# A change to a kernel

A Trainium2 kernel in raw Bass. Each change is traced through the code before it is run; then its result is given, and at the end why.

## The inputs

From the reference program:

~~~python
kernel_name = 'mk_decoder_postln_d1_seqx_r4_195c32'
~~~

The reference program's inputs, by name, type and shape:

~~~text
x: float32 [4, 512, 512]
ctx_1024: float32 [4, 512, 256]
L0_attn_Wq: float32 [512, 512]
L0_attn_Wk: float32 [512, 512]
L0_attn_Wv: float32 [512, 512]
L0_attn_Wo: float32 [512, 512]
L0_attn_lambda_q1: float32 [16]
L0_attn_lambda_k1: float32 [16]
L0_attn_lambda_q2: float32 [16]
L0_attn_lambda_k2: float32 [16]
L0_attn_gamma: float32 [32]
L0_xattn_Wq: float32 [512, 512]
L0_xattn_bq: float32 [512]
L0_xattn_Wk: float32 [256, 512]
L0_xattn_bk: float32 [512]
L0_xattn_Wv: float32 [256, 512]
L0_xattn_bv: float32 [512]
L0_xattn_Wkv_dca: float32 [256, 1024]
L0_xattn_bkv_dca: float32 [1024]
L0_xattn_qn_w: float32 [32]
L0_xattn_qn_b: float32 [32]
L0_xattn_kn_w: float32 [32]
L0_xattn_kn_b: float32 [32]
L0_xattn_kn_dca_w: float32 [32]
L0_xattn_kn_dca_b: float32 [32]
L0_xattn_Wo: float32 [512, 512]
L0_xattn_bo: float32 [512]
L0_ffn_wq_gate: int32 [1408, 512]
L0_ffn_s_gate: float32 [1408]
L0_ffn_wq_up: int32 [1408, 512]
L0_ffn_s_up: float32 [1408]
L0_ffn_wq_down: int32 [512, 1408]
L0_ffn_s_down: float32 [512]
~~~

## The kernel

This version passes the check below. Parts that the changes do not touch are left out, as marked.

~~~python
from contextlib import ExitStack
import concourse.bass as bass
from concourse import mybir
F32 = mybir.dt.float32
F32R = mybir.dt.float32r
I32 = mybir.dt.int32
ALU = mybir.AluOpType
ACT = mybir.ActivationFunctionType
AX_X = mybir.AxisListType.X
ENGINES = [mybir.EngineType.SP, mybir.EngineType.DVE, mybir.EngineType.Activation,
           mybir.EngineType.Pool, mybir.EngineType.PE]
P = 128
B, S, E = 4, 512, 512
# ... lines 14 to 19 left out
TT = S // P
# ... lines 21 to 23 left out
G = P // HW
# ... lines 25 to 27 left out
BATCHES = 2
LOOP_SEMS = 180
DMA = 16
LN_AND_EXP = "natural_log_exp_and_others"
def loop_over_batch(nc, ctx, names, build, batches=1):
    sems = {n: ctx.enter_context(nc.semaphore(n, num=LOOP_SEMS + i)) for i, n in enumerate(names)}
# ... lines 34 to 40 left out
        self.tiles, self.sems = tiles, sems
# ... lines 42 to 50 left out
def three_products(pe, out, weights, moving, first, last):
# ... lines 52 to 54 left out
    return pe.matmul(out, w_lo, m_hi, start=False, stop=last)
def split_weights(nc, ctx, name, sources, width, integers=False, centre=()):
# ... lines 57 to 60 left out
    with ExitStack() as inner:
# ... lines 62 to 69 left out
        with nc.Block() as block:
# ... lines 71 to 88 left out
            def _(dve):
                steps = 0
                for n, (piece, _) in enumerate(sources):
                    dve.wait_ge(raw_in[n % slots], DMA * (n // slots + 1))
                    full = raw[:, n % slots, :]
                    if piece in centre:
# ... lines 95 to 98 left out
                        dve.scalar_tensor_tensor(
                            by_head, mean[:, n % slots, :].unsqueeze(2).broadcast_to([P, width // HW, HW]),
                            -1.0 / HW, by_head, ALU.mult, ALU.add).then_inc(centred, 1)
# ... lines 102 to 111 left out
def self_projections(nc, t, scratch):
    with ExitStack() as ctx:
# ... lines 114 to 119 left out
        products = sb("rope_products", [P, 2, 4, S])
# ... lines 121 to 137 left out
        def build(block, b, sems):
# ... lines 139 to 175 left out
            def _(pool):
                for n in range(len(turns)):
# ... lines 178 to 180 left out
                    pool.tensor_tensor(rotated[:, n % 2, 0:S], products[:, n % 2, 0, :], products[:, n % 2, 1, :],
                                       ALU.subtract)
                    pool.tensor_tensor(rotated[:, n % 2, S:2 * S], products[:, n % 2, 2, :],
                                       products[:, n % 2, 3, :], ALU.add).then_inc(sems["rotated_ready"], 1)
# ... lines 185 to 189 left out
            def _(dve):
# ... lines 191 to 195 left out
                for n, (m, j) in enumerate(turns):
# ... lines 197 to 200 left out
                    dve.tensor_tensor(products[:, n % 2, 0, :], bank.tile(even)[:, :], trig[:, 0, :], ALU.mult)
                    dve.tensor_tensor(products[:, n % 2, 2, :], bank.tile(even)[:, :], trig[:, 1, :],
                                      ALU.mult)
                    dve.wait_ge(bank.full(odd), bank.round(odd) + 1)
                    dve.tensor_tensor(products[:, n % 2, 1, :], bank.tile(odd)[:, :], trig[:, 1, :],
                                      ALU.mult)
                    dve.tensor_tensor(products[:, n % 2, 3, :], bank.tile(odd)[:, :], trig[:, 0, :],
                                      ALU.mult).then_inc(sems["products_ready"], 1)
# ... lines 209 to 228 left out
def attention(nc, t, scratch, kind):
    cross = kind == "cross"
    NHB = H // G if cross else 2 * H // G
    NH = BATCHES * NHB
    RW = HW if cross else HD
    SCALE = float(RW) ** -0.5
    BIAS = 96
    ROWS = BIAS + (4 if cross else 2)
    NK = MAIN if cross else S
    NM = 2 * 16 if cross else 16
    STEPS = NH * TT
    SLOTS, PB = 4, 4
    with ExitStack() as ctx:
        sb = lambda n, shape, dt=F32: ctx.enter_context(nc.sbuf_tensor(f"{kind}_{n}", shape, dt))
        q_stack = sb("q_stack", [P, SLOTS, 4, S], F32R)
        k_stack = sb("k_stack", [P, SLOTS, 4, S], F32R)
        probs = sb("probs", [P, PB, 4, S])
        partial = sb("partial", [P, 2, 4, S])
        NV = TT + cross
        v = sb("v", [P, BATCHES, NV, E])
        ones = sb("ones", [P, HW])
        ident = sb("ident", [P, P])
        head_mean = sb("head_mean", [P, P])
        key_rows = sb("key_rows", [P, S])
        neg_max = sb("neg_max", [P, 2, NM])
        m_hi, m_lo = sb("m_hi", [P, 2, P]), sb("m_lo", [P, 2, P])
        log_sum = sb("log_sum", [P, S])
        inv_sum = sb("inv_sum", [P, S])
        first = sb("first", [P, S])
        out = sb("out", [P, 2, S])
        lam = sb("lam", [P, 4, HD])
        lam_sums = sb("lam_sums", [P, 2])
        lam_work = sb("lam_work", [P, 3, HD])
        neg_lam = sb("neg_lam", [P, 1])
        gamma = sb("gamma", [P, 2])
        diff = sb("diff", [P, 2, S])
        mean_sq = sb("mean_sq", [P, 2, S])
        ps_s = [ctx.enter_context(nc.psum_tensor(f"{kind}_ps_s{n}", [P, S], F32)) for n in range(2)]
        ps_t = [ctx.enter_context(nc.psum_tensor(f"{kind}_ps_t{n}", [P, 2 * S], F32)) for n in range(2)]
        ps_o = ctx.enter_context(nc.psum_tensor(f"{kind}_ps_o", [P, S], F32))
        ps_l = ctx.enter_context(nc.psum_tensor(f"{kind}_ps_l", [P, S], F32))
        sem = lambda n: ctx.enter_context(nc.semaphore(f"{kind}_{n}"))
        const_in, const_set, lam_in, lam_done = sem("const_in"), sem("const_set"), sem("lam_in"), sem("lam_done")
        with nc.Block() as block:
            @block.sync
            def _(sp):
                sp.dma_start(ident[:, :], t["ident"]).then_inc(const_in, DMA)
                sp.dma_start(head_mean[:, :], t["head_mean"]).then_inc(const_in, DMA)
                sp.dma_start(key_rows[BIAS:BIAS + 4, :], t["key_rows"]).then_inc(const_in, DMA)
                if not cross:
                    for n, name in enumerate(("lambda_q1", "lambda_k1", "lambda_q2", "lambda_k2")):
                        sp.dma_start(lam[:, n, :], t[name].partition_broadcast(P)).then_inc(lam_in, DMA)
                    sp.dma_start(gamma[:, 0:1], t["gamma"]).then_inc(lam_in, DMA)
                sp.wait_ge(const_in, 3 * DMA)
            @block.vector
            def _(dve):
                dve.memset(ones[:, :], 1.0)
                dve.memset(q_stack[:, :, :, :].bitcast(F32), 0.0)
                dve.memset(k_stack[:, :, :, :].bitcast(F32), 0.0).then_inc(const_set, 1)
                dve.wait_ge(const_set, 1)
                if cross:
                    dve.wait_ge(const_in, 3 * DMA)
                    for n in range(SLOTS):
                        for u in range(4):
                            dve.tensor_copy(k_stack[BIAS:ROWS, n, u, :], key_rows[BIAS:ROWS, :])
                else:
                    dve.memset(k_stack[BIAS:ROWS, :, :, :].bitcast(F32), 1.0)
                    dve.wait_ge(lam_in, 5 * DMA)
                    for n in range(2):
                        dve.tensor_tensor(lam_work[:, n, :], lam[:, 2 * n, :], lam[:, 2 * n + 1, :],
                                          ALU.mult).then_inc(lam_done, 1)
                    dve.wait_ge(lam_done, 2)
                    dve.tensor_reduce(lam_sums[:, :], lam_work[:, 0:2, :], AX_X, ALU.add).then_inc(lam_done, 1)
                    dve.tensor_scalar(gamma[:, 1:2], gamma[:, 0:1], 1.0 - LAMBDA_INIT, None, ALU.mult)
                    dve.wait_ge(lam_done, 4)
                    dve.scalar_tensor_tensor(neg_lam[:, :], lam_work[:, 2, 1:2], -LAMBDA_INIT, lam_work[:, 2, 0:1],
                                             ALU.add, ALU.subtract)
            @block.scalar
            def _(act):
                if not cross:
                    act.wait_ge(lam_done, 3)
                    act.activation(lam_work[:, 2, 0:2], lam_sums[:, :], ACT.Exp).then_inc(lam_done, 1)
        def early(h):
            return [("scores", h, u, n) for u in range(4) for n in range(TT)]
        SHARE = (0, 6, 9, 12, 16)
        uses = {-1: early(0) + [("maxima", 0)] + early(1) + [("maxima", 1)]}
        for h in range(NH):
            for c in range(TT):
                u = []
                if c == 0 and 2 <= h + 1 < NH:
# ... lines 319 to 325 stand in the diff
        use_at = {key: i for i, key in enumerate(k for st in range(-1, STEPS + 1) for k in uses[st])}
        products = {st: [] for st in range(STEPS + 3)}
# ... lines 328 to 336 stand in the diff
        sum_of = {key: ("dca_sum" if key[0] == "dca" else "sum_first", key[1]) for key in results}
        names = ["v_in0", "v_in1", *(f"{n}{i}" for n in ("stack_in", "bias_in") for i in range(SLOTS)),
                 "scores_ready", "scores_read", "turned_hi", "shifted_ready",
                 "exp_done", "added", "products_done", "log_done", "inverse_done", "output_read",
                 "diff_done", "squares_done", "rms_log", "rms_done", "out_done",
                 "out_stored0", "out_stored1"]
        NOUTB = NHB if cross else NHB // 2
        NOUT = BATCHES * NOUTB
        assert BATCHES == 2
        NB = 4 if cross else 2
        def build(block, b, sems):
            stack_in = [sems[f"stack_in{n}"] for n in range(SLOTS)]
            bias_in = [sems[f"bias_in{n}"] for n in range(SLOTS)]
            out_stored = [sems[f"out_stored{n}"] for n in range(2)]
            def scratch_of(name, batch):
                rest = " ".join("defg"[:len(scratch[name].shape) - 1])
                return scratch[name].rearrange(f"(i j) {rest} -> i j {rest}", j=BATCHES)[bass.ds(b, 1), batch]
            @block.sync
            def _(sp):
                def gather(h):
                    if h >= SLOTS:
                        sp.wait_ge(sems["shifted_ready"], 2 * TT * (h - SLOTS + 1))
                    batch, hb = divmod(h, NHB)
                    for m, stack, kinds in (("q", q_stack, (0, 0, 1)), ("k", k_stack, (0, 1, 0))):
                        for term, part in enumerate(kinds):
                            if cross:
                                src = scratch_of("c" + m, batch)[:, part, hb]
                            else:
                                r0 = (hb % 4) * 4 * HD
                                src = scratch_of(m, batch)[:, part, hb // 4, r0:r0 + 4 * HD]
                            sp.dma_start(stack[term * RW:(term + 1) * RW, h % SLOTS, :, :].bitcast(F32),
                                         src.rearrange("a (c r) n -> r (a c) n", c=4)
                                         ).then_inc(stack_in[h % SLOTS], DMA)
                def bias(h):
                    sp.wait_ge(sems["scores_read"], use_at["maxima", h] + 1)
                    for n in range(NB):
                        part = (m_hi, m_lo)[n % 2]
                        sp.dma_start(
                            q_stack[BIAS + n:BIAS + n + 1, h % SLOTS, :, :].bitcast(F32)
                            .rearrange("a u (t n) -> a (u t) n", t=TT),
                            part[16 * (n // 2):16 * (n // 2) + 16, h % 2, :]).then_inc(bias_in[h % SLOTS], DMA)
                def store(g):
                    sp.wait_ge(sems["out_done"], g + 1)
                    batch, gb = divmod(g, NOUTB)
                    sp.dma_start(scratch_of("ctx" if cross else "attn", batch)[:, gb]
                                 .rearrange("a p n -> p (a n)"), out[:, g % 2, :]).then_inc(out_stored[g % 2], DMA)
                gather(0)
                gather(1)
                for batch in range(BATCHES):
                    sp.dma_start(v[:, batch, :, :].rearrange("p t n -> p (t n)"),
                                 scratch_of("cv" if cross else "v", batch).rearrange("a p n -> p (a n)")
                                 ).then_inc(sems[f"v_in{batch}"], DMA)
                gather(2)
                bias(0)
                gather(3)
                bias(1)
                for h in range(NH):
                    if h + SLOTS < NH:
# ... lines 395 to 401 stand in the diff
                store(NOUT - 1)
                for n in range(2):
                    sp.wait_ge(out_stored[n], DMA * ((NOUT + 1 - n) // 2))
            @block.tensor
            def _(pe):
                def run(key):
                    i = use_at[key]
                    if i >= 2:
                        pe.wait_ge(sems["scores_read"], i - 1)
                    bank = ps_s[i % 2]
                    if key[0] == "scores":
                        _, h, u, n = key
                        if u == 0 and n == 0:
                            pe.wait_ge(stack_in[h % SLOTS], 6 * DMA * (h // SLOTS + 1))
                        pe.matmul(bank[:, :], q_stack[0:BIAS, h % SLOTS, u, n * P:(n + 1) * P],
                                  k_stack[0:BIAS, h % SLOTS, u, :], start=True, stop=True
                                  ).then_inc(sems["scores_ready"], 1)
                    elif key[0] == "maxima":
                        pe.wait_ge(sems["scores_read"], use_at["scores", key[1], 3, TT - 1] + 1)
                        pe.transpose(bank[0:NM, 0:P], neg_max[:, key[1] % 2, :], ident[:, :]
                                     ).then_inc(sems["scores_ready"], 1)
                    else:
                        pe.wait_ge(sems["squares_done"], key[1] + 1)
                        pe.matmul(bank[:, :], head_mean[:, :], mean_sq[:, 0, :], start=True, stop=True
                                  ).then_inc(sems["scores_ready"], 1)
                def shifted(st, pair):
                    h, c = divmod(st, TT)
                    if c == 0 and pair == 0:
                        pe.wait_ge(bias_in[h % SLOTS], NB * DMA * (h // SLOTS + 1))
                    e = 2 * st + pair
                    if e >= 2:
                        pe.wait_ge(sems["exp_done"], e - 1)
                    for i in range(2):
                        mm = pe.matmul(ps_t[pair][:, i * S:(i + 1) * S],
                                       k_stack[0:ROWS, h % SLOTS, 2 * pair + i, c * P:(c + 1) * P],
                                       q_stack[0:ROWS, h % SLOTS, 2 * pair + i, :], start=True, stop=True)
                    mm.then_inc(sems["shifted_ready"], 1)
                def product(key):
                    kind_of, h = key[:2]
                    batch, hb = divmod(h, NHB)
                    c = key[2] if kind_of == "pv" else TT - 1
                    sums = kind_of in ("sum_last", "sum_first", "dca_sum")
                    begins = kind_of in ("sum_last", "dca_sum", "dca") or kind_of == "pv" and c == 0
                    ends = kind_of in ("sum_first", "dca_sum", "dca") or kind_of == "pv" and c == TT - 1
                    if kind_of == "sum_first":
                        pe.wait_ge(sems["added"], 4 * (h + 1))
                        moving = partial[:, h % 2]
                    else:
                        pe.wait_ge(sems["exp_done"], 2 * (TT * h + c + 1))
                        moving = probs[:, (TT * h + c) % PB]
                    if kind_of == "pv" and hb == 0 and c == 0:
                        pe.wait_ge(sems[f"v_in{batch}"], DMA)
                    if begins:
                        former = result_at[("dca", h) if kind_of in ("dca", "dca_sum") else ("pv", h, TT - 1)]
                        if former:
                            pe.wait_ge(sems["log_done" if sums else "output_read"], former)
                    for u in range(4):
                        rows = slice(HW * u, HW * (u + 1))
                        if sums:
                            w = ones[:, :]
                            if cross and kind_of != "sum_first":
                                w = last_keys[:, 1 if kind_of == "dca_sum" else 0, :]
                        else:
                            head = 4 * hb + u if cross else G * (hb // 2) + u
                            w = v[:, batch, TT if kind_of == "dca" else c, head * HW:(head + 1) * HW]
                        mm = pe.matmul((ps_l if sums else ps_o)[rows, :], w, moving[:, u, :], start=begins, stop=ends)
                    mm.then_inc(sems["products_done"], 1)
                for key in uses[-1]:
                    run(key)
                for st in range(STEPS + 3):
                    early_ones = list(uses[st]) if st < STEPS else []
                    others = ([("shifted", pair) for pair in range(2)] if st < STEPS else []) + products[st]
                    for n, key in enumerate(others):
                        if key[0] == "shifted":
                            shifted(st, key[1])
                        else:
                            product(key)
                        for early_key in early_ones[n * len(early_ones) // len(others):
                                                    (n + 1) * len(early_ones) // len(others)]:
                            run(early_key)
                for key in uses[STEPS]:
                    run(key)
            @block.scalar
            def _(act):
                def inverse(key):
                    n = result_at[key]
                    if n:
                        act.wait_ge(sems["inverse_done"], n)
                    act.wait_ge(sems["products_done"], product_at[sum_of[key]] + 1)
                    act.activation(log_sum[:, :], ps_l[:, :], ACT.Ln).then_inc(sems["log_done"], 1)
                    act.wait_ge(sems["log_done"], n + 1)
                    if n:
                        act.wait_ge(sems["output_read"], n)
                    act.activation(inv_sum[:, :], log_sum[:, :], ACT.Exp, scale=-1.0).then_inc(sems["inverse_done"], 1)
                def rms(g):
                    act.wait_ge(sems["scores_read"], use_at["rms", g] + 1)
                    act.activation(mean_sq[:, 0, :], mean_sq[:, 1, :], ACT.Ln).then_inc(sems["rms_log"], 1)
                    act.wait_ge(sems["rms_log"], g + 1)
                    act.activation(mean_sq[:, 1, :], mean_sq[:, 0, :], ACT.Exp, scale=-0.5).then_inc(sems["rms_done"], 1)
                nc.scalar.preload_act_table_set(LN_AND_EXP)
                for st in range(STEPS + 3):
                    if st < STEPS:
                        for pair in range(2):
# ... lines 505 to 511 stand in the diff
                            act.activation(probs[:, st % PB, 2 * pair:2 * pair + 2, :].rearrange("p u n -> p (u n)"),
                                           ps_t[pair][:, :], ACT.Exp, scale=SCALE).then_inc(sems["exp_done"], 1)
# ... lines 514 to 526 stand in the diff
                            total = partial[:, h % 2, 2 * pair:2 * pair + 2, :]
                            pool.wait_ge(sems["exp_done"], 2 * st + pair + 1)
                            if c == 1 and h >= 2:
                                pool.wait_ge(sems["products_done"], product_at["sum_first", h - 2] + 1)
                            if c == 2:
                                pool.wait_ge(sems["added"], 4 * h + pair + 1)
# ... lines 533 to 538 stand in the diff
                    i = use_at[key]
                    bank = ps_s[i % 2]
                    dve.wait_ge(sems["scores_ready"], i + 1)
                    if key[0] == "scores":
                        _, h, u, n = key
                        if u == 0 and n == 0 and h >= 2:
                            dve.wait_ge(sems["scores_ready"], use_at["maxima", h - 2] + 1)
                        col = 4 * u + n
                        if cross:
                            dve.tensor_reduce(neg_max[:, h % 2, col:col + 1], bank[:, 0:NK], AX_X, ALU.max,
                                              negate=True)
                            red = dve.tensor_reduce(neg_max[:, h % 2, 16 + col:17 + col], bank[:, NK:S], AX_X,
                                                    ALU.max, negate=True)
                        else:
                            red = dve.tensor_reduce(neg_max[:, h % 2, col:col + 1], bank[:, :], AX_X, ALU.max,
                                                    negate=True)
                        red.then_inc(sems["scores_read"], 1)
                    elif key[0] == "maxima":
                        h = key[1]
                        if h >= 2:
                            dve.wait_ge(bias_in[(h - 2) % SLOTS], NB * DMA * ((h - 2) // SLOTS + 1))
                        dve.tensor_copy(m_hi[0:NM, h % 2, :].bitcast(F32R), bank[0:NM, 0:P]
                                        ).then_inc(sems["turned_hi"], 1)
                        dve.wait_ge(sems["turned_hi"], h + 1)
                        dve.tensor_tensor(m_lo[0:NM, h % 2, :].bitcast(F32R), bank[0:NM, 0:P],
                                          m_hi[0:NM, h % 2, :], ALU.subtract).then_inc(sems["scores_read"], 1)
                    else:
                        g = key[1]
                        if g:
                            dve.wait_ge(sems["out_done"], g)
                        dve.tensor_scalar(mean_sq[:, 1, :], bank[:, :], RMS_EPS, None, ALU.add
                                          ).then_inc(sems["scores_read"], 1)
                def normalise(key):
                    n = result_at[key]
                    dve.wait_ge(sems["inverse_done"], n + 1)
                    dve.wait_ge(sems["products_done"], product_at[key] + 1)
                    if n % 2 == 0:
                        if n:
                            dve.wait_ge(sems["out_done"] if cross else sems["diff_done"], n // 2)
                        dve.tensor_tensor(first[:, :], ps_o[:, :], inv_sum[:, :], ALU.mult
                                          ).then_inc(sems["output_read"], 1)
                        return
                    dve.tensor_tensor(diff[:, 0, :], ps_o[:, :], inv_sum[:, :], ALU.mult).then_inc(sems["output_read"], 1)
                def combine(key):
                    n = result_at[key]
                    g = n // 2
                    dve.wait_ge(sems["output_read"], n + 1)
                    if cross:
                        if g >= 2:
                            dve.wait_ge(out_stored[g % 2], DMA * (g // 2))
# ... lines 589 to 627 stand in the diff
            mask_in, mask_set = sem("mask_in"), sem("mask_set")
            with nc.Block() as block:
                @block.sync
                def _(sp):
                    sp.dma_start(masks[:, :], t["masks"]).then_inc(mask_in, DMA)
                @block.vector
                def _(dve):
                    dve.wait_ge(mask_in, DMA)
                    for n in range(2):
                        dve.tensor_scalar(last_keys[:, n, :], ones[:, :], masks[:, n:n + 1], None, ALU.mult)
        loop_over_batch(nc, ctx, names, build, BATCHES)
def middle(nc, t, scratch):
    with ExitStack() as ctx:
        sources = [(("wo", k), t["wo"][k * P:(k + 1) * P, :]) for k in range(EC)]
        sources += [(("xwq", k), t["xwq"][k * P:(k + 1) * P, :]) for k in range(EC)]
        for m in ("xwk", "xwv"):
            sources += [((m, k), t[m][k * P:(k + 1) * P, :]) for k in range(CC)]
        for m, c in (("xwk_dca", 0), ("xwv_dca", E)):
            sources += [((m, k), t["xwkv_dca"][k * P:(k + 1) * P, c:c + E]) for k in range(CC)]
        centre = [p for p, _ in sources if p[0] in ("xwq", "xwk", "xwk_dca")]
        w = split_weights(nc, ctx, "w3", sources, E, centre=centre)
        sb = lambda n, shape, dt=F32: ctx.enter_context(nc.sbuf_tensor(f"m_{n}", shape, dt))
        DEPTH = 4
        a_raw = sb("a_raw", [P, EC, S])
        y_hi, y_lo = sb("y_hi", [P, EC, S], F32R), sb("y_lo", [P, EC, S], F32R)
        c_raw = sb("c_raw", [P, CC, S])
        c_hi, c_lo = sb("c_hi", [P, CC, S], F32R), sb("c_lo", [P, CC, S], F32R)
        x_in = sb("x_in", [P, TT, E])
        centred = sb("centred", [P, DEPTH, S])
        squares = sb("squares", [P, DEPTH, S])
        scale = sb("scale", [P, DEPTH, S])
        normed = sb("normed", [P, 2, S])
        parts = sb("parts", [P, 2, 2, S])
        v = sb("v", [P, 2, E])
        bv = sb("bv", [P, 2, E])
        stats = sb("stats", [P, TT, 6])
        moments = sb("moments", [P, TT, 2])
        log_var = sb("log_var", [P, TT])
        rstd = sb("rstd", [P, TT])
        ident, head_mean, centring = sb("ident", [P, P]), sb("head_mean", [P, P]), sb("centring", [P, P])
        bias_raw, bias = sb("bias_raw", [P, 3, EC]), sb("bias", [P, 3, EC])
        affine = sb("affine", [P, 6])
        masks = sb("masks", [P, 2])
        eps = sb("eps", [P, 2])
        psum = [ctx.enter_context(nc.psum_tensor(f"ps3_{n}", [P, S], F32)) for n in range(8)]
        const_in = ctx.enter_context(nc.semaphore("m_const_in"))
        bias_ready = ctx.enter_context(nc.semaphore("m_bias_ready"))
        with nc.Block() as block:
            @block.sync
            def _(sp):
                for tile, name in ((ident, "ident"), (head_mean, "head_mean"), (centring, "centring"),
                                   (masks, "masks")):
                    sp.dma_start(tile[:, :], t[name]).then_inc(const_in, DMA)
                sp.dma_start(bias_raw[:, :, :], t["head_bias"]).then_inc(const_in, DMA)
                sp.dma_start(affine[:, :], t["head_affine"]).then_inc(const_in, DMA)
                sp.dma_start(bv[:, 0, :], t["xbv"].partition_broadcast(P)).then_inc(const_in, DMA)
                sp.dma_start(bv[:, 1, :], t["xbkv_dca"][E:2 * E].partition_broadcast(P)).then_inc(const_in, DMA)
                sp.wait_ge(const_in, 8 * DMA)
            @block.vector
            def _(dve):
                dve.memset(eps[:, 0:1], LN_EPS)
                dve.memset(eps[:, 1:2], HEAD_EPS)
                dve.wait_ge(bias_ready, 1)
                dve.tensor_copy(bias[:, :, :].rearrange("p n k -> p (n k)"), psum[0][:, 0:3 * EC])
            @block.tensor
            def _(pe):
                pe.wait_ge(const_in, 8 * DMA)
                pe.matmul(psum[0][:, 0:3 * EC], centring[:, :], bias_raw[:, :, :].rearrange("p n k -> p (n k)"),
                          start=True, stop=True).then_inc(bias_ready, 1)
        heads = [("k", j) for j in range(EC)] + [("q", j) for j in range(EC)]
        order = [("wo", n) for n in range(TT)] + [("k", j) for j in range(EC)] + [("v", n) for n in range(TT + 1)]
        order += [("turn", k) for k in range(EC)] + [("kvar", j) for j in range(EC)]
        order += [("q", 0), ("q", 1), ("qvar", 0), ("q", 2), ("qvar", 1), ("q", 3), ("qvar", 2), ("qvar", 3)]
        names = ["a_in", "c_in", "x_in", "a_hi", "a_lo", "c_hi", "c_lo", "z_done", "stats_done", "moments_done",
                 "log_done", "rstd_done", "x1_done", "x1_out", "y_hi_done", "y_lo_done", "centred_done",
                 "squares_done", "head_log", "scale_done", "scaled_done", "normed_done", "hi_done", "lo_done",
                 "parts_out0", "parts_out1", "v_done", "vm_done", "v_out0", "v_out1"] + Banks.names(8)
        def build(block, b, sems):
            bank = Banks(order, psum, sems)
            parts_out = [sems["parts_out0"], sems["parts_out1"]]
# ... lines 708 to 735 left out
            def _(act):
# ... lines 737 to 743 left out
                def centre(n):
# ... lines 745 to 761 left out
                    act.activation(squares[:, n % DEPTH, :], centred[:, n % DEPTH, :], ACT.Square
                                   ).then_inc(sems["squares_done"], 1)
# ... lines 764 to 817 left out
            def _(dve):
# ... lines 819 to 841 left out
                for n in range(TT):
                    dve.tensor_scalar(x_in[:, n, :], z[:, n, :], moments[:, n, 0:1], rstd[:, n:n + 1],
                                      ALU.subtract, ALU.mult).then_inc(sems["x1_done"], 1)
                def affine_norm(n):
# ... lines 846 to 848 left out
                    dve.tensor_tensor(centred[:, n % DEPTH, :], centred[:, n % DEPTH, :], scale[:, n % DEPTH, :], ALU.mult
# ... lines 850 to 853 left out
                    if m == "k":
                        dve.tensor_scalar(normed[:, n % 2, 0:MAIN], centred[:, n % DEPTH, 0:MAIN],
                                          affine[:, 2:3], affine[:, 3:4], ALU.mult, ALU.add)
                        dve.tensor_scalar(normed[:, n % 2, MAIN:S], centred[:, n % DEPTH, MAIN:S],
                                          affine[:, 4:5], affine[:, 5:6], ALU.mult, ALU.add
                                          ).then_inc(sems["normed_done"], 1)
                    else:
                        dve.tensor_scalar(normed[:, n % 2, :], centred[:, n % DEPTH, :],
                                          affine[:, 0:1], affine[:, 1:2], ALU.mult, ALU.add
                                          ).then_inc(sems["normed_done"], 1)
                for n in range(TT + 1):
# ... lines 865 to 871 left out
                    if n >= TT - 1:
                        dve.wait_ge(sems["vm_done"], n - TT + 2)
                        dve.tensor_scalar(v[:, n % 2, :], v[:, n % 2, :], masks[:, n // TT:n // TT + 1], None,
                                          ALU.mult).then_inc(sems["v_done"], 1)
# ... lines 876 to 883 left out
            def _(pe):
                for key in order:
# ... lines 886 to 931 left out
                    else:
                        n = heads.index((m[0], j))
                        pe.wait_ge(sems["squares_done"], n + 1)
                        mm = pe.matmul(ps[:, :], head_mean[:, :], squares[:, n % DEPTH, :], start=True, stop=True)
                    mm.then_inc(bank.full(key), 1)
        loop_over_batch(nc, ctx, names, build)
def ffn(nc, t, scratch):
    with ExitStack() as ctx:
# ... lines 940 to 971 left out
        names = ["a_in", "x_in", "biased", "a_hi", "a_lo", "wo_full", "z_done", "stats_done", "moments_done",
                 "log_done", "rstd_done", "x2_done", "y_hi_done", "y_lo_done", "silu_done", "hidden_done",
                 "h_hi_done", "h_lo_done", "down_done", "y_full", "scaled_done", "out_done",
                 "out_stored"] + Banks.names(4)
        def build(block, b, sems):
# ... lines 977 to 980 left out
            def _(sp):
# ... lines 982 to 985 left out
                sp.wait_ge(sems["out_done"], TT)
                sp.dma_start(t["out"][bass.ds(b, 1)].rearrange("a (t p) e -> p (a t) e", p=P), x_in[:, :, :]
                             ).then_inc(sems["out_stored"], DMA)
                sp.wait_ge(sems["out_stored"], DMA)
# ... lines 990 to 1021 left out
            def _(dve):
# ... lines 1023 to 1034 left out
                def scale(turn, done):
                    dve.wait_ge(sems["moments_done"], TT * (turn + 1))
                    dve.wait_ge(sems["rstd_done"], turn + 1)
                    for n in range(TT):
                        dve.tensor_scalar(x_in[:, n, :], z[:, n, :], moments[:, n, 0:1], rstd[:, n:n + 1],
                                          ALU.subtract, ALU.mult).then_inc(done, 1)
# ... lines 1041 to 1051 left out
                for c in range(FC):
# ... lines 1053 to 1057 left out
                    dve.scalar_tensor_tensor(hidden[:, c % 2, :], bank.tile(("wu", c))[:, :], s_up[:, 1, c:c + 1],
                                             silu[:, :], ALU.mult, ALU.mult).then_inc(sems["hidden_done"], 1)
# ... lines 1060 to 1064 left out
                for n in range(TT):
                    dve.wait_ge(sems["y_full"], n + 1)
                    dve.tensor_tensor(z[:, n, :], ps_y[n][:, :], s_down[:, :], ALU.mult).then_inc(sems["scaled_done"], 1)
# ... lines 1068 to 1070 left out
                scale(1, sems["out_done"])
# ... lines 1072 to 1118 left out
def build(nc, t):
# ... lines 1120 to 1127 left out
    attention(nc, t, scratch, "cross")
# ... lines 1129 to 1132 left out
def kernel(**inputs):
# ... lines 1134 to 1141 left out
    arrays = {
# ... lines 1143 to 1151 left out
        "gamma": np.tile(a["L0_attn_gamma"], G)[:, None],
# ... lines 1153 to 1176 left out
~~~

## The check

Each version is built for the chip and then run in the instruction-level simulator with its race detector on. The run must end, and the outputs must be finite and agree with the reference within bounds. A version can fail by a data race, a semaphore race, a deadlock, NaN or inf, wrong values, a read of memory that it has not written, or a refusal by the build. The simulator fills memory that was never written with NaN and refuses most reads of bytes that still belong to an earlier tile.

## Change 1, to the kernel above

~~~diff
--- before.py
+++ after.py
@@ -319,7 +319,7 @@
                     u.append(("maxima", h + 1))
                 if h + 2 < NH:
                     u += early(h + 2)[SHARE[c]:SHARE[c + 1]]
-                if not cross and c == 2 and h % 2 == 0 and h:
+                if not cross and c == 3 and h % 2 == 0 and h:
                     u.append(("rms", h // 2 - 1))
                 uses[TT * h + c] = u
         uses[STEPS] = [] if cross else [("rms", NH // 2 - 1)]
@@ -328,9 +328,9 @@
         for h in range(NH):
             for c, st in enumerate((2, 2, 3) if cross else (1, 2, 3)):
                 products[TT * h + st].append(("pv", h, c))
-            products[TT * h + TT] += [("pv", h, TT - 1), ("sum_last", h), ("sum_first", h)]
+            products[TT * h + TT] += [("sum_last", h), ("sum_first", h), ("pv", h, TT - 1)]
             if cross:
-                products[TT * h + TT + 1] += [("dca", h), ("dca_sum", h)]
+                products[TT * h + TT + 1] += [("dca_sum", h), ("dca", h)]
         product_at = {key: i for i, key in enumerate(k for st in range(STEPS + 3) for k in products[st])}
         results = [k for k in product_at if k[0] == "dca" or k[0] == "pv" and k[2] == TT - 1]
         result_at = {key: i for i, key in enumerate(results)}
@@ -395,7 +395,7 @@
                         gather(h + SLOTS)
                     if h + 2 < NH:
                         bias(h + 2)
-                    if not cross and h % 2 == 0 and h:
+                    if not cross and h % 2 and h > 1:
                         store(h // 2 - 1)
                     if cross and h:
                         store(h - 1)
@@ -505,7 +505,7 @@
                             act.wait_ge(sems["shifted_ready"], 2 * st + pair + 1)
                             if st >= PB and pair == 0:
                                 h, c = divmod(st - PB, TT)
-                                last = ("pv", h, c) if c < TT - 1 else ("dca_sum" if cross else "sum_last", h)
+                                last = ("dca", h) if cross and c == TT - 1 else ("pv", h, c)
                                 act.wait_ge(sems["products_done"], product_at[last] + 1)
                                 if c < TT - 1:
                                     act.wait_ge(sems["added"], 4 * h + (2 if c < 2 else 4))
@@ -514,13 +514,27 @@
                     for key in products[st]:
                         if key in result_at:
                             inverse(key)
-                    if not cross and st % (2 * TT) == 3 and st > 3 and st < STEPS:
+                    if not cross and st % (2 * TT) == TT and TT < st < STEPS:
                         rms(st // (2 * TT) - 1)
                 if not cross:
                     rms(NH // 2 - 1)
             @block.gpsimd
             def _(pool):
+                def squares(g):
+                    pool.wait_ge(sems["diff_done"], g + 1)
+                    if g:
+                        pool.wait_ge(sems["rms_done"], g)
+                    pool.tensor_tensor(mean_sq[:, 0, :], diff[:, 1, :], diff[:, 1, :], ALU.mult
+                                       ).then_inc(sems["squares_done"], 1)
+                def finish(g):
+                    pool.wait_ge(sems["rms_done"], g + 1)
+                    if g >= 2:
+                        pool.wait_ge(out_stored[g % 2], DMA * (g // 2))
+                    pool.scalar_tensor_tensor(out[:, g % 2, :], diff[:, 1, :], gamma[:, 1:2], mean_sq[:, 1, :],
+                                              ALU.mult, ALU.mult).then_inc(sems["out_done"], 1)
                 for h in range(NH):
+                    if not cross and h % 2 == 0 and h:
+                        squares(h // 2 - 1)
                     for c in (1, 2):
                         for pair in range(2):
                             st = TT * h + c
@@ -533,6 +547,11 @@
                             pool.tensor_tensor(total, probs[:, (st - 1) % PB, 2 * pair:2 * pair + 2, :] if c == 1 else total,
                                                probs[:, st % PB, 2 * pair:2 * pair + 2, :], ALU.add
                                                ).then_inc(sems["added"], 1)
+                    if not cross and h % 2 == 0 and h:
+                        finish(h // 2 - 1)
+                if not cross:
+                    squares(NH // 2 - 1)
+                    finish(NH // 2 - 1)
             @block.vector
             def _(dve):
                 def read(key):
@@ -589,39 +608,24 @@
                         dve.tensor_tensor(out[:, g % 2, :], diff[:, 0, :], first[:, :], ALU.add
                                           ).then_inc(sems["out_done"], 1)
                         return
+                    if g:
+                        dve.wait_ge(sems["out_done"], g)
                     dve.scalar_tensor_tensor(diff[:, 1, :], diff[:, 0, :], neg_lam[:, 0:1], first[:, :],
                                              ALU.mult, ALU.add).then_inc(sems["diff_done"], 1)
-                    dve.wait_ge(sems["diff_done"], g + 1)
-                    if g:
-                        dve.wait_ge(sems["rms_done"], g)
-                    dve.tensor_tensor(mean_sq[:, 0, :], diff[:, 1, :], diff[:, 1, :], ALU.mult
-                                      ).then_inc(sems["squares_done"], 1)
-                def finish(g):
-                    dve.wait_ge(sems["rms_done"], g + 1)
-                    if g >= 2:
-                        dve.wait_ge(out_stored[g % 2], DMA * (g // 2))
-                    dve.scalar_tensor_tensor(out[:, g % 2, :], diff[:, 1, :], gamma[:, 1:2], mean_sq[:, 1, :],
-                                             ALU.mult, ALU.mult).then_inc(sems["out_done"], 1)
                 for key in uses[-1]:
                     read(key)
                 for st in range(STEPS + 3):
                     finished = [key for key in products.get(st - 1, []) if key in result_at]
                     early_ones = list(uses[st]) if st < STEPS else []
-                    for key in early_ones[:1]:
-                        read(key)
                     for key in finished:
                         normalise(key)
-                    for key in early_ones[1:]:
+                    for key in early_ones:
                         read(key)
                     for key in finished:
                         if result_at[key] % 2:
                             combine(key)
-                    if not cross and st % (2 * TT) == 3 and 3 < st < STEPS:
-                        finish(st // (2 * TT) - 1)
                 for key in uses[STEPS]:
                     read(key)
-                if not cross:
-                    finish(NH // 2 - 1)
         if cross:
             last_keys = sb("last_keys", [P, 2, HW])
             masks = sb("masks", [P, 2])
~~~

### Trace

1. The hunks in diff order.
 - `uses`: `("rms", g)` moves from c == 2 to c == 3. It touches the `ps_s` banks and the indices of `use_at`.
 - `products`: the sums go before `("pv", h, TT - 1)`, and `dca_sum` before `dca`. This touches `ps_l`, `ps_o` and `product_at`.
 - SP: `store` moves to odd h.
 - Scalar: the key that releases a `probs` slot changes, and `rms` moves to st % 8 == 4.
 - Pool: it gains `squares` and `finish`, touching `mean_sq`, `diff`, `gamma`, `out`, `squares_done` and `out_done`.
 - Vector: it loses both, gains an `out_done` wait in `combine`, and runs `normalise` before every early read.

2. Sizes. `HW` is left out, but `head * HW` within E and `rows` with four u over 128 partitions give HW = 32 and G = 4. H is also left out; with H = 16, self has NHB 8, NH 16, STEPS 64, NOUT 8, and cross has NHB 4, NH 8, STEPS 32.

3. `rms` keys. Self uses h = 2, 4, ..., 14 at c == 3: steps 11, 19, ..., 59 carry g = 0..6, and `uses[64]` carries g = 7. Scalar fires where `st % (2 * TT) == TT and TT < st < STEPS`: st = 12, 20, ..., 60, with `st // 8 - 1` = 0..6, then `rms(7)`. The counts match, and each call in the loop comes one step after its key. PE, Vector and `use_at` all walk the same `uses`, so bank parity follows by itself.

4. Product order on `ps_l`. Step 4h+4 is now `sum_last` (start), `sum_first` (stop), `pv` c = 3. Nothing else writes `ps_l` between the first two. `sum_last` waits `log_done` >= `former`, so the Ln of the preceding result has read the bank. In `ps_o` the group begun by pv c = 0 stays open during the sums, but they are in another PSUM tensor, so its written bits are not cleared. `normalise` waits `product_at[key] + 1`, the last pv. `inverse` waits `product_at[sum_of[key]] + 1`, which still names the sum.

5. Cross order. `dca_sum` waits `log_done` >= 2h+1, which Scalar gives in iteration 4h+4. `dca` waits `output_read` >= 2h+1, given by Vector at the head of iteration 4h+5. The last `dca` is at step 33; Vector handles it in iteration 34, inside range(35). Result indices stay pv = 2h, dca = 2h+1.

6. Is a `probs` slot released too soon? Self chunk 3 is read by `sum_last`, then `pv` c = 3; the wait names the pv, which is now later. Cross chunk 3 is read by `sum_last`, pv, `dca_sum`, `dca`; the wait names `dca`, the last. The Trainium skill's TensorE page states that matmuls complete in program order, so the count covers the earlier readers. For c < 3, the pv wait and `added` are as before.

7. Vector now normalises before any early read. Could PE need one of those reads before it finishes the product being waited for? In Vector iteration st the key comes from PE step st-1. A `run(i)` in step st-1 waits `scores_read` >= i-1, and all keys of step st-1 are read in iteration st-1. The inverse comes from Scalar iteration st-1, whose exps need shifted(st-1). Bias for head h+1 needs maxima(h+1), read in iteration 4h, before shifted(4h+4). In step 4h+5 of self, pv(h+1, 0) waits `output_read` >= h+1, which is the first action of Vector iteration 4h+5 and needs only PE step 4h+4. No cycle.

8. Pool `squares(g)` at the start of head h = 2g+2, for example g = 0, h = 2. It waits `diff_done` >= 1, from `combine` in Vector iteration 9, and thus holds back the adds of head 2. Does iteration 9 need those adds? Its normalise takes head 1, whose adds are complete. Its reads need PE step 9: shifted(9) needs the exps of step 8, pv(2, 0) needs `exp_done` 18 and `output_read` 2. The exps of steps 8 to 11 wait on `added` up to 8 only, which belongs to heads 0 and 1. The first exp to need the adds of head 2 is st 12. No cycle.

9. PE `rms` at the end of step 11 waits `squares_done` >= 1, reachable after iteration 9. Vector reads the bank in iteration 11, then Scalar `rms(0)` runs after exp(12) and the inverse for head 2. Exp(12) waits `added` >= 10 and that inverse needs `added` 12 through `sum_first`. Pool issues those adds before `finish(0)`, so the placement of `finish` after the c loop is what prevents a cycle. Head 3's adds wait until `rms_done`, but Scalar iteration 12 needs none of them.

10. Buffers. `mean_sq[:, 0]`: `squares(g)` waits `rms_done` >= g, and the former Exp followed the Ln and the matmul through `rms_log` and `scores_read`. `mean_sq[:, 1]`: Vector's rms read waits `out_done` >= g, so `finish(g-1)` has read it. Pool reads it after `rms_done` >= g+1.
 - `diff[:, 1]`: both readers are now on Pool. `combine` for g >= 1 waits `out_done` >= g. `finish(g-1)` waited for rms, which waited for `squares(g-1)`, so that wait covers both readers. The wait is reachable: `combine(1)` is in iteration 17, and `finish(0)` follows Scalar iteration 12.
 - `diff[:, 0]` and `first`: `normalise` with even n still waits `diff_done` >= n//2, and the odd one follows it.

11. Pool against itself. The Trainium skill's GPSIMD page warns that consecutive Pool instructions are no barrier between cores when one reads partitions another core wrote. `squares` and `finish` read `diff`, `gamma` and `mean_sq[:, 1]`, written by Vector or Scalar, never by a preceding Pool instruction. The adds keep their `added` wait.

12. `out` and SP. `store` now runs at h = 3, 5, ..., 15 with `h // 2 - 1` = 0..6, then `store(7)`. At h = 3, SP has passed bias(5), which needs maxima(5), step 16; `out_done` 1 comes around step 12. At h = 15 it waits `out_done` 7, around step 60. `finish(g)` for g >= 2 waits `out_stored[g % 2]` >= 16·(g//2): g = 2 needs store(0), issued after maxima(5) at step 16, while `finish(2)` comes at step 28. Only stores of lower g can have raised that semaphore, since store(g) needs `finish(g)`. The final waits, 64 each, match four stores per slot.

13. Tail. `combine(7)` is in iteration 65 and waits `out_done` 7. Pool `squares(7)` follows, then PE `uses[64]`, Vector's read, Scalar `rms(7)`, Pool `finish(7)`, `store(7)`. Each has its counterpart. In cross, the Pool additions are guarded by `not cross`, and `out_done` is raised only by Vector. So each semaphore in `names` has one incrementing engine per kind.

14. Legality. Both new Pool instructions have fp32 SBUF operands and none in PSUM, so the PSUM ban is met. The removed Vector instructions had the same shapes. Whether the build takes `scalar_tensor_tensor` with a [P, 1] pointer scalar on Pool, the Trainium skill does not say; it gives no exclusion beyond PSUM. This stays an open risk. Pool's elementwise path computes in fp32, so the values should stay within bounds.

15. Weighing. No ordering fault was found. The riskiest new accesses are Pool's reads of `diff[:, 1]` while Vector moves on, closed by `dve.wait_ge(sems["out_done"], g)` in `combine`. The main way to fail would be a refusal of the Pool instruction. The forecast is a pass.

Verdict before the run: it passes the check (chance of passing: 82 in 100).

### Result

The version was refused by the build.

~~~text
ValueError: I-2958: Engine Pool is invalid for TensorScalarPtr instruction. Must be DVE. A scalar_tensor_tensor runs only on the Vector engine (DVE), and the compiler refuses the program. Use nc.vector.scalar_tensor_tensor
  line 36, in loop_over_batch: build(block, b, sems)
  line 521, in build: @block.gpsimd
  line 551, in _: finish(h // 2 - 1)
  line 533, in finish: pool.scalar_tensor_tensor(out[:, g % 2, :], diff[:, 1, :], gamma[:, 1:2], mean_sq[:, 1, :],
~~~

## Trying a fix

Step 14's open risk is the fault: I-2958 refuses `pool.scalar_tensor_tensor` in `finish`, reached from the call after the c loop. `finish` must stay on Pool, so two `tensor_tensor` multiplies are needed, with a semaphore wait between them; `squares` is already legal, and no other printed Pool instruction has that form.

~~~diff
--- before.py
+++ after.py
@@ -339,5 +339,5 @@
                  "scores_ready", "scores_read", "turned_hi", "shifted_ready",
                  "exp_done", "added", "products_done", "log_done", "inverse_done", "output_read",
-                 "diff_done", "squares_done", "rms_log", "rms_done", "out_done",
+                 "diff_done", "squares_done", "rms_log", "rms_done", "scaled_done", "out_done",
                  "out_stored0", "out_stored1"]
         NOUTB = NHB if cross else NHB // 2
@@ -531,6 +531,9 @@
                     if g >= 2:
                         pool.wait_ge(out_stored[g % 2], DMA * (g // 2))
-                    pool.scalar_tensor_tensor(out[:, g % 2, :], diff[:, 1, :], gamma[:, 1:2], mean_sq[:, 1, :],
-                                              ALU.mult, ALU.mult).then_inc(sems["out_done"], 1)
+                    pool.tensor_tensor(out[:, g % 2, :], diff[:, 1, :], mean_sq[:, 1, :], ALU.mult
+                                       ).then_inc(sems["scaled_done"], 1)
+                    pool.wait_ge(sems["scaled_done"], g + 1)
+                    pool.tensor_tensor(out[:, g % 2, :], out[:, g % 2, :], gamma[:, 1:2].broadcast_to([P, S]),
+                                       ALU.mult).then_inc(sems["out_done"], 1)
                 for h in range(NH):
                     if not cross and h % 2 == 0 and h:
~~~

Pool already runs `tensor_tensor` multiplies and adds here. The wait on `scaled_done` orders the second multiply after the first, and `out_done` still rises once per g, after every read of `diff` and `mean_sq`. The list grows from 27 to 28 semaphores, numbers 180 to 207. The multiplication order changes only rounding. The remaining risks are the broadcast of `gamma` on Pool and an ordering fault that the refusal hid; both look small. Chance of passing: 86 in 100.

The patched version passed the check.

The run confirms that Pool takes both multiplies, the `gamma` broadcast included, and that no hidden ordering fault shows; the patched version was not run on a chip. The patch cures the fault and keeps the move to Pool, giving up one fused instruction for two and a wait. "`finish` must stay on Pool" is too strong: moving `finish`, with its single instruction, back to `dve` would also remove the refusal, at the cost of part of the change.

## Why change 1 failed

The rule that decides the case is the builder's, and it comes from the message: `scalar_tensor_tensor` is accepted only on the Vector engine. No wait, count or buffer enters into it, for the operands are fp32 in SBUF and only the engine is refused. The kernel before the change issued the same instruction from `dve`, and that protected it.

The trace in hindsight. Step 14 went wrong. It named `scalar_tensor_tensor` on Pool with a [P, 1] scalar and left it as an open risk, which step 15 then weighed as a pass. Not having found an exclusion was taken for leave. The printed code gave a hint, not a proof: before the change every printed `scalar_tensor_tensor` stood on `dve`, while the printed Pool compute was only `tensor_tensor`. Only the builder's rule for that instruction would have settled it before the run.

Step 8 holds when it says "The first exp to need the adds of head 2 is st 12". The line `act.wait_ge(sems["added"], 4 * h + (2 if c < 2 else 4))` is used only under `c < TT - 1`, so st 12, with st - PB = 8, is indeed first and needs `added` 10, the count that step 9 gives.

The refused version never tested the ordering findings of steps 7 to 13, since no program was built. The patched version keeps that order, adds one wait inside `finish`, and passed the check with its race detector on, which agrees with them.

To carry over. When a change moves an instruction from Vector to Pool, check that this very instruction is allowed on Pool before tracing its semaphores; a legal `tensor_tensor` there says nothing about `scalar_tensor_tensor`, which the build accepts only on DVE.
